# A change to a kernel

A Trainium2 kernel in raw Bass. Each change is traced through the code before it is run; then its result is given, and at the end why.

## The inputs

From the reference program:

~~~python
kernel_name = 'mk_early_fusion_embed_d1_tok_img512_r4_e080c5'
~~~

The reference program's inputs, by name, type and shape:

~~~text
x: float32 [16, 32, 32, 29]
x_txt: int32 [16, 77]
L0_tok_W: float32 [29, 128]
L0_txt_pos_table: float32 [512, 128]
L0_txt_nest_table: float32 [16, 128]
L0_txt_seg_table: float32 [8, 128]
L0_txt_W: float32 [384, 128]
L0_attn_kernel: float32 [24, 128, 64]
L0_attn_head_kernel: float32 [512, 128]
L0_ffn_ln_scale: float32 [128]
L0_ffn_ln_bias: float32 [128]
L0_ffn_shared_in_w: float32 [512, 128]
L0_ffn_shared_out_w: float32 [128, 256]
L0_ffn_shared_out_b: float32 [128]
L0_ffn_expert_in_w: float32 [512, 128]
L0_ffn_expert_out_weight: float32 [8, 128, 256]
L0_ffn_expert_out_bias: float32 [8, 128]
L0_ffn_group_gate_w: float32 [2, 128]
L0_ffn_expert_gate_w: float32 [8, 128]
L0_ffn_group_bias: float32 [2]
L0_ffn_expert_bias: float32 [8]
~~~

## The kernel

This version passes the check below. Parts that the changes do not touch are left out, as marked.

~~~python
from contextlib import ExitStack
import numpy as np
import concourse.bass as bass
from concourse import mybir
from concourse.alu_op_type import AluOpType as ALU
F32 = mybir.dt.float32
F32R = mybir.dt.float32r
I32 = mybir.dt.int32
ACT = mybir.ActivationFunctionType
AX = mybir.AxisListType
P = 128
B, HW, F = 16, 1024, 29
TXT = 77
T = HW + TXT
TP = T + 1
IMG = HW // P
NT = IMG + 1
TW = NT * P
D = 128
H, DH = 8, 64
PAIRS = H // 2
CHUNK = 368
CHUNKS = [(0, CHUNK), (CHUNK, CHUNK), (2 * CHUNK, TP - 2 * CHUNK)]
NC = len(CHUNKS)
STEPS = NC * NT
ALL = PAIRS * STEPS
GW = 3 * P
E, EG, HID = 8, 4, 256
KC = HID // P
HALF = H * DH // 2
EPS = 1e-5
NEST, SEG = 16, 8
LANES = 4
SB = 3
NP = 3
PROJ = [4 + j for j in range(NT)]
STATS, TURN, GATE, WEIGHTS = 13, 18, 22, 25
EMBED = 59
MAXROW = 23
STORE = 102
PAUSE = ("pause",)
DIV = 4
def rows(t):
    return P if t < IMG else TXT
def queries(j):
    return P if j < IMG else TP - IMG * P
LOAD = {"v": (48, 0, 36), "qk": (48, 95, 130), "max": (16, 50, 0), "maxrow": (10, 50, 0), "sum": (65, 0, 36),
        "proj": (88, 20, 0), "turn1": (30, 50, 50), "turn2": (30, 0, 50), "gate": (60, 180, 0),
        "count": (30, 0, 50), "up": (48, 60, 20), "upx": (48, 60, 36), "shared": (66, 20, 0),
        "expert": (135, 155, 0), "turnx": (20, 0, 40), "embed": (90, 70, 0)}
STEP = (130, 0, 70)
JOB = {"invert": 63, "scale": 45, "split": 50, "statistics": 90, "moments": 130, "rank": 200, "weights": 200}
EVEN_MAX, EVEN_V, EVEN_POST = (0, 1, 0), (1, 0, 0), (1, 0.5, 0)
def projections(p):
    return [("qk", p, "kq"[n % 2], n // 2) for n in range(2 * NC)]
def maxima(p):
    units, first_need, seen = [], {}, set()
    for n in range(1, 2 * NC):
        c0, cw = CHUNKS[(n - 1) // 2]
        new = [("max", p, i, j, c) for i in range(2) for j in range(NT) for c in range(n // 2 + 1)
               if j * P + queries(j) <= c0 + cw and (i, j, c) not in seen]
        seen |= {u[2:] for u in new}
        first_need[new[0]] = projections(p)[0 if n == 1 else n:n + 1]
        units += new
    return units, first_need
def load(u):
    return LOAD["upx" if u[0] == "up" and u[2:] == (1, u[3], 1) else u[0]]
def plan(attn, post, prep):
    at = [[] for _ in range(ALL)]
    used = [list(STEP) if attn else [0, 0, 0] for _ in range(ALL)]
    def job(s, name):
        used[s][1] += JOB[name]
    def put(s, u):
        at[s].append(u)
        used[s] = [a + b for a, b in zip(used[s], load(u))]
        if u[0] == "sum":
            for part in range(DIV):
                job(s + 1 + part, "invert")
            job(s + 1 + DIV, "scale")
        if load(u) == LOAD["upx"]:
            job(s + 2, "split")
    def fill(units, first, last, weights):
        def weighted(loads):
            return sum(w * x for w, x in zip(weights, loads))
        def place(level):
            s, backlog, places = first, 0, []
            for u in units:
                while s <= last and (u == PAUSE or weighted(used[s]) + backlog >= level):
                    backlog = max(0, backlog + weighted(used[s]) - level)
                    s += 1
                    if u == PAUSE:
                        break
                if s > last:
                    return None
                if u != PAUSE:
                    places.append((s, u))
                    backlog += weighted(load(u))
            return places
        level = 50
        while place(level) is None:
            level += 2
        for s, u in place(level):
            put(s, u)
    if attn:
        for q in range(PAIRS * NC - 1):
            put(NT * (q + 1) + 2, ("sum", q))
    if post:
        put(1, ("sum", PAIRS * NC - 1))
        for j in range(NT):
            put(PROJ[j], ("proj", j))
        for g in range(3):
            job(PROJ[3 * g + 2] + 1, "statistics")
            put(TURN + g, ("turn2", g))
        job(STATS, "moments")
        put(GATE, ("gate",))
        job(GATE + 1, "rank")
        job(WEIGHTS, "weights")
        put(WEIGHTS + 2, ("count",))
    if prep:
        put(EMBED, ("turnx",))
        for g in range(2):
            put(EMBED + 1 + g, ("embed", g))
        for g in range(2):
            job(EMBED + 2 + g, "statistics")
        job(EMBED + 4, "moments")
        for g in range(3):
            put(EMBED + 11 + g, ("turn1", g))
    for p in range(PAIRS):
        if (attn and p < PAIRS - 1) or (prep and p == PAIRS - 1):
            nxt = (p + 1) % PAIRS
# ... lines 131 to 139 left out
        units = []
# ... lines 141 to 147 left out
class Segment:
    def __init__(self, attn, post, prep, before):
        self.attn, self.post, self.prep = attn, post, prep
        self.ends = post
        self.at = plan(attn, post, prep)
        self.before = before
# ... lines 154 to 156 left out
        for units in self.at:
# ... lines 158 to 163 left out
    def after(self, times):
        return [b + times * u for b, u in zip(self.before, self.uses)]
    def value(self, it, u):
        k = self.bank[u]
        return it * self.uses[k] + self.before[k] + self.order[u]
def fusion_kernel(nc, x, x_txt, tok_w, pos, nest, seg, txt_w, attn_w, head_w, ln_scale, ln_bias,
                  sh_in, sh_out, sh_out_b, ex_in, ex_out, ex_out_b, group_w, expert_w,
                  group_b, expert_b, pe_table, out):
    ctx = ExitStack()
    text_dram = nc.dram_tensor("text_rows", (B, TXT, D), F32, kind="Internal").ap()
    resid_dram = nc.dram_tensor("resid_rows", (B, P, NT * D), F32, kind="Internal").ap()
    def sb(stack, name, shape, dt=F32):
        return stack.enter_context(nc.sbuf_tensor(name, shape, dt))
    def sem(name):
        return ctx.enter_context(nc.semaphore(name))
    scores = ctx.enter_context(nc.psum_tensor("scores", [P, SB, 512], F32))
    o_ps = ctx.enter_context(nc.psum_tensor("o_ps", [P, 512], F32))
    work = ctx.enter_context(nc.psum_tensor("work", [P, LANES, 512], F32))
# ... lines 182 to 187 left out
    wo = sb(ctx, "wo", [P, PAIRS, D])
# ... lines 189 to 208 left out
    with ExitStack() as tmp:
# ... lines 210 to 235 left out
        N_ZEROED = 4
        @block.gpsimd
        def _(pool):
            nc.gpsimd.memset(ident[:], 0.0).then_inc(s_pool, 1)
            pool.wait_ge(s_pool, 1)
            nc.gpsimd.affine_select(out=ident[:], in_=ident[:], compare_op=ALU.not_equal, fill=1.0,
                                    base=0, pattern=[[-1, P]], channel_multiplier=1).then_inc(s_pool, 1)
            nc.gpsimd.iota(iota_e[:], pattern=[[1, NEST]], base=0, channel_multiplier=0,
                           allow_small_or_imprecise_dtypes=True).then_inc(s_pool, 1)
        @block.sync
        def _(sp):
# ... lines 247 to 257 left out
            sp.dma_start(attn_raw[:], attn_w.rearrange("a p n -> p a n")).then_inc(raw_loaded, 16)
            sp.dma_start(wo[:], head_w.rearrange("(a p) n -> p a n", p=P)).then_inc(raw_loaded, 16)
            sp.dma_start(ln_cols[:, 0:1], ln_scale.rearrange("(p a) -> p a", a=1)).then_inc(raw_loaded, 16)
            sp.dma_start(ln_cols[:, 1:2], ln_bias.rearrange("(p a) -> p a", a=1)).then_inc(raw_loaded, 16)
# ... lines 262 to 277 left out
        NG = len(groups)
# ... lines 279 to 311 left out
        @block.scalar
        def _(act):
            act.wait_ge(raw_loaded, 16 * 28)
            v = attn_raw[:].rearrange("p (h w) n -> p w h n", w=3)
            nc.scalar.copy(wqk_hi[:, 0], v[:, 0])
            nc.scalar.copy(wqk_hi[:, 1], v[:, 1])
            nc.scalar.copy(wv_hi[:].rearrange("p (h n) -> p h n", h=H), v[:, 2]).then_inc(s_hi, 1)
            for g, group in enumerate(groups):
                act.wait_ge(s_turned, 12 + g)
                w = work[:, g % LANES, :]
                if g < 2:
                    nc.scalar.copy(up_hi[:, g].rearrange("p a n -> p (a n)"), w).then_inc(s_hi, 1)
                    continue
                for i in range(len(group)):
# ... lines 326 to 331 left out
        def _(dve):
# ... lines 333 to 338 left out
            def then(ins):
                done[0] += 1
                ins.then_inc(chain, 1)
                dve.wait_ge(chain, done[0])
            dve.wait_ge(loaded, 16)
            dve.wait_ge(zeroed, N_ZEROED)
# ... lines 345 to 384 left out
            for g in range(4):
                dve.wait_ge(s_turned, 8 + g)
                nc.vector.tensor_tensor(text_h[:, 4 * g:4 * g + 4, :],
                                        work[0:TXT, g, :].rearrange("p (a b) -> p a b", a=4),
                                        base[:].unsqueeze(1).broadcast_to((TXT, 4, D)), ALU.add).then_inc(s_taken, 1)
            for g, group in enumerate(groups):
                dve.wait_ge(s_hi, 2 + g)
                w = work[:, g % LANES, :]
                if g < 2:
                    nc.vector.tensor_tensor(up_lo[:, g].rearrange("p a n -> p (a n)"), w,
                                            up_hi[:, g].rearrange("p a n -> p (a n)"), ALU.subtract).then_inc(s_taken, 1)
                    continue
                for i in range(len(group)):
                    m = 4 * (g - 2) + i
                    e, k = m // KC, m % KC
# ... lines 400 to 407 left out
            nc.vector.tensor_tensor(wv_lo[:].rearrange("p (h n) -> p h n", h=H), v[:, 2],
                                    wv_hi[:].rearrange("p (h n) -> p h n", h=H), ALU.subtract)
    yt_hi = sb(ctx, "yt_hi", [P, TW], F32R)
    yt_lo = sb(ctx, "yt_lo", [P, TW], F32R)
    q_a = [[sb(ctx, f"q_a{r}{i}", [P, TP], F32R) for i in range(2)] for r in range(2)]
    k_a = [[sb(ctx, f"k_a{r}{i}", [P, TP], F32R) for i in range(2)] for r in range(2)]
    q_b = [[sb(ctx, f"q_b{r}{i}", [P, TP], F32R) for i in range(2)] for r in range(2)]
    k_b = [[sb(ctx, f"k_b{r}{i}", [P, TP], F32R) for i in range(2)] for r in range(2)]
    values = sb(ctx, "values", [P, NT, H * DH])
    probs = sb(ctx, "probs", [P, NP, 2, CHUNK])
    sums = sb(ctx, "sums", [P, 2, 2, CHUNK])
    heads_t = sb(ctx, "heads_t", [P, PAIRS, TW])
    part_max = sb(ctx, "part_max", [P, 2 * NT, NC])
    neg_max = sb(ctx, "neg_max", [P, 2 * NT])
    max_rows = sb(ctx, "max_rows", [2 * NT, P], F32R)
    h_in = sb(ctx, "h_in", [P, NT, D])
    h_out = sb(ctx, "h_out", [P, NT, D])
    normed = sb(ctx, "normed", [P, NT * D])
    x_t = normed[:, 0:2 * P]
    counts = sb(ctx, "counts", [P, 12, 32])
    counts_t = sb(ctx, "counts_t", [P, 3 * P])
    flat_hi = sb(ctx, "flat_hi", [P, GW], F32R)
    flat_lo = sb(ctx, "flat_lo", [P, GW], F32R)
    hid = sb(ctx, "hid", [P, 2, KC, GW])
    hid_hi = sb(ctx, "hid_hi", [P, KC, GW], F32R)
# ... lines 433 to 440 left out
    rstd = [sb(ctx, f"rstd_{n}", [P, NT]) for n in range(2)]
    shift = [sb(ctx, f"shift_{n}", [P, NT]) for n in range(2)]
    logits = sb(ctx, "logits", [P, NT, 2 + E])
    g_on = sb(ctx, "g_on", [P, 2, NT])
    e_sel = sb(ctx, "e_sel", [P, NT, EG])
    e_tmp = sb(ctx, "e_tmp", [P, NT, EG])
    e_exp = sb(ctx, "e_exp", [P, NT, EG])
    e_max = sb(ctx, "e_max", [P, NT])
    rank = sb(ctx, "rank", [P, NT, EG])
    beats = sb(ctx, "beats", [P, 3, NT, 3])
    four = sb(ctx, "four", [P, EG])
    den = sb(ctx, "den", [P, 2, NT])
    comb = sb(ctx, "comb", [P, NT, E])
    filled = [sem(f"work_filled{k}") for k in range(LANES)]
    drained = [sem(f"work_drained{k}") for k in range(LANES)]
    x_loaded = sem("x_loaded")
    seeded = sem("seeded")
    resid_stored = sem("resid_stored")
    resid_loaded = sem("resid_loaded")
    out_stored = sem("out_stored")
    max_loaded = sem("max_loaded")
    scores_ready = sem("scores_ready")
    probs_ready = sem("probs_ready")
    probs_used = sem("probs_used")
    sums_done = sem("sums_done")
    heads_out = sem("heads_out")
    heads_scaled = sem("heads_scaled")
    qk_hi = sem("qk_hi")
# ... lines 469 to 484 left out
    PREPARED = 2
# ... lines 486 to 493 left out
    epi = Segment(False, True, False, last.after(1))
    def wait(eng, s, v):
        if not isinstance(v, int) or v > 0:
            eng.wait_ge(s, v)
    def wait_filled(eng, seg, it, u):
        wait(eng, filled[seg.bank[u]], seg.value(it, u))
    def wait_drained(eng, seg, it, *units):
        for k in range(LANES):
            of_bank = [u for u in units if seg.bank[u] == k]
            if of_bank:
                wait(eng, drained[k], seg.value(it, max(of_bank, key=seg.order.get)))
    def wait_bank(eng, seg, it, u, *needed):
        wait(eng, drained[seg.bank[u]], seg.value(it, u) - 1)
        wait_drained(eng, seg, it, *[n for n in needed if seg.bank[n] != seg.bank[u]])
    def run(eng, step):
        def iteration(seg, it, b):
            for s in range(ALL):
                step(seg, it, b, s)
        iteration(pro, 0, -1)
        iteration(first, 0, 0)
        with eng.Fori(1, B - 1) as b:
            iteration(loop, b - 1, b)
        iteration(last, 0, B - 1)
        iteration(epi, 0, B)
    def cut(s):
        return s // STEPS, s % STEPS // NT, s % NT
    def summed(s):
        return (NT - 1) * (s // NT) + max(s % NT, 1)
    block = ctx.enter_context(nc.Block())
    @block.tensor
    def _(pe):
        def needs(u):
            if u in (("v", 0, 0), ("qk", 0, "k", 0)):
                return [("turn1", g) for g in range(3)]
            if u[0] == "max":
                return max_needs.get(u, [])
            if u[0] == "gate":
                return [("turn2", g) for g in range(3)]
            if u[0] == "shared":
                return [("up", u[1] // 3, 0, k, 1) for k in range(KC)] + [("count",)]
            if u[0] == "embed":
                return [("turnx",)]
            return []
        def unit(seg, it, b, u):
            k, kind = seg.bank[u], u[0]
# ... lines 539 to 553 left out
            elif kind == "max":
                _, p, i, j, c = u
                c0, cw = CHUNKS[c]
                n = queries(j)
                mm = nc.tensor.matmul(w[0:n, 0:cw], q_a[p % 2][i][:, j * P:j * P + n],
                                      k_a[p % 2][i][:, c0:c0 + cw], start=True, stop=True)
            elif kind == "maxrow":
                pe.wait_ge(max_ready, PAIRS * b + (u[1] - 1) % PAIRS + 2)
                mm = nc.tensor.transpose(w[0:2 * NT, 0:P], neg_max[:], ident[:])
            elif kind == "sum":
                q = u[1]
                bb = b - 1 if q == PAIRS * NC - 1 else b
                pe.wait_ge(sums_done, (NT - 1) * (PAIRS * NC * bb + q + 1))
                cw = CHUNKS[q % NC][1]
                for i in range(2):
                    mm = nc.tensor.matmul(w[64 * i:64 * i + 64, 0:cw], ones[:], sums[:, q % 2, i, 0:cw],
                                          start=True, stop=True)
            elif kind == "proj":
                j = u[1]
                if j == 0:
                    pe.wait_ge(heads_scaled, PAIRS * NC * b - 1)
                if (j + 1) * P > CHUNKS[-1][0] and j * P <= CHUNKS[-1][0]:
                    pe.wait_ge(heads_scaled, PAIRS * NC * b)
                for p in range(PAIRS):
                    mm = nc.tensor.matmul(w[:, 0:D], heads_t[:, p, j * P:(j + 1) * P], wo[:, p, :],
                                          start=(p == 0), stop=(p == PAIRS - 1))
            elif kind in ("turn1", "turn2"):
                g, n = u[1], int(kind == "turn2")
                item = b - 1 if n else b + 1
                pe.wait_ge(norm_ready[n], NT * item + 3 * g + 3)
                for j in range(3):
                    mm = nc.tensor.transpose(w[:, j * P:(j + 1) * P],
                                             normed[:, (3 * g + j) * P:(3 * g + j + 1) * P], ident[:])
            elif kind == "gate":
                for j in range(NT):
                    mm = nc.tensor.matmul(w[:, j * (2 + E):(j + 1) * (2 + E)], normed[:, j * P:(j + 1) * P],
                                          gate_w[:], start=True, stop=True)
            elif kind == "count":
                pe.wait_ge(counted, b)
                for g in range(3):
                    mm = nc.tensor.transpose(w[:, g * P:(g + 1) * P],
                                             counts[:, 4 * g:4 * g + 4, :].rearrange("p a n -> p (a n)"), ident[:])
            elif kind == "up":
# ... lines 597 to 618 left out
            elif kind == "turnx":
# ... lines 620 to 622 left out
                for g in range(2):
                    mm = nc.tensor.transpose(w[:, g * P:(g + 1) * P],
                                             counts[:, 4 * g:4 * g + 4, :].rearrange("p a n -> p (a n)"), ident[:])
            elif kind == "embed":
                g = u[1]
                mm = nc.tensor.matmul(w, x_t[:, g * P:(g + 1) * P], tok_blocks[:].rearrange("p a n -> p (a n)"),
                                      start=True, stop=True)
            mm.then_inc(filled[k], 1)
        def score(seg, b, s):
            p, c, t = cut(s)
            if s % STEPS == 0:
                pe.wait_ge(max_loaded, 64 * (PAIRS * b + p + 1))
            c0, cw = CHUNKS[c]
            n = rows(t)
            for i in range(2):
                h = 2 * s + i
                wait(pe, probs_ready, 2 * ALL * b + h - SB + 1)
                o = scores[0:n, h % SB, 0:cw]
                nc.tensor.matmul(o, k_a[p % 2][i][:, t * P:t * P + n], q_a[p % 2][i][:, c0:c0 + cw],
                                 start=True, stop=False)
                nc.tensor.matmul(o, k_b[p % 2][i][:, t * P:t * P + n], q_b[p % 2][i][:, c0:c0 + cw],
                                 start=False, stop=True).then_inc(scores_ready, 1)
        def weigh(seg, it, b, s):
            p, c, t = cut(s)
            pe.wait_ge(probs_ready, 2 * (ALL * b + s + 1))
            if s == 0:
                for k in range(LANES):
                    wait(pe, drained[k], it * seg.uses[k] + seg.before[k])
            if s == ALL // 2:
                wait_drained(pe, seg, it, *[("v", 1, j) for j in range(NT)])
            if t == 0:
                wait(pe, heads_out, PAIRS * NC * b + s // NT)
            cw, n = CHUNKS[c][1], rows(t)
            for i in range(2):
                h = 2 * p + i
                mm = nc.tensor.matmul(o_ps[64 * i:64 * i + 64, 0:cw], values[0:n, t, h * DH:(h + 1) * DH],
                                      probs[0:n, s % NP, i, 0:cw], start=(t == 0), stop=(t == NT - 1))
            mm.then_inc(probs_used, 1)
        def step(seg, it, b, s):
            units = seg.at[s]
            if seg.attn:
                score(seg, b, s)
            if s == 0 and seg.ends:
                weigh(seg, it, b - 1, ALL - 1)
            if seg.attn and s > 0:
                early = len(units) // 2 if s % NT else 0
                for u in units[:early]:
                    unit(seg, it, b, u)
                units = units[early:]
                weigh(seg, it, b, s - 1)
            for u in units:
                unit(seg, it, b, u)
        pe.wait_ge(prepared, PREPARED)
        run(pe, step)
    @block.scalar
    def _(act):
        def unit(seg, it, b, u):
            k, kind = seg.bank[u], u[0]
            w = work[:, k, :]
            if kind not in ("v", "qk", "sum", "turn1", "turn2", "count", "up", "turnx") or (kind == "up" and u[4]):
                return
            wait_filled(act, seg, it, u)
            if kind == "v":
                _, half, j = u
                wait(act, probs_used, ALL * b if half else ALL * b + ALL // 2)
                nc.scalar.copy(values[:, j, half * HALF:(half + 1) * HALF], w[:, 0:HALF]).then_inc(drained[k], 1)
            elif kind == "qk":
                _, p, what, c = u
                c0, cw = CHUNKS[c]
                for i in range(2):
                    src = w[64 * i:64 * i + 64, 0:cw]
                    a, z = (k_a, k_a) if what == "k" else (q_a, q_b)
                    nc.scalar.copy(a[p % 2][i][0:64, c0:c0 + cw], src)
                    o = 64 if what == "k" else 0
                    nc.scalar.copy(z[p % 2][i][o:o + 64, c0:c0 + cw], src).then_inc(qk_hi, 1)
            elif kind == "sum":
                q = u[1]
                cw = CHUNKS[q % NC][1]
                nc.scalar.copy(sums[:, q % 2, 0, 0:cw], w[:, 0:cw]).then_inc(drained[k], 1)
            elif kind == "turn1":
                g = u[1]
                nc.scalar.copy(yt_hi[:, g * GW:(g + 1) * GW], w[:, 0:GW]).then_inc(yt_hi_ready, 1)
            elif kind == "turn2":
                g = u[1]
                nc.scalar.activation(normed[:, g * GW:(g + 1) * GW], w[:, 0:GW], ACT.Identity,
                                     bias=ln_cols[:, 1:2], scale=ln_cols[:, 0:1]).then_inc(drained[k], 1)
            elif kind == "count":
                nc.scalar.copy(counts_t[:], w[:, 0:3 * P]).then_inc(drained[k], 1)
            elif kind == "turnx":
                nc.scalar.copy(x_t, w[:, 0:2 * P]).then_inc(drained[k], 1)
            elif kind == "up":
                _, c, path, k2, half = u
                nc.scalar.activation(hid[:, path, k2, :], w[:, 0:GW], ACT.Tanh, scale=0.5).then_inc(tanh_ready, 1)
        def normalise(n, item, src, g):
            act.wait_ge(shift_ready[n], item + 1)
            for j in range(3 * g, 3 * g + 3):
                nc.scalar.activation(normed[:, j * D:(j + 1) * D], src[:, j, :], ACT.Identity,
                                     bias=shift[n][:, j:j + 1], scale=rstd[n][:, j:j + 1]).then_inc(norm_ready[n], 1)
        def heads(seg, it, b, q):
            act.wait_ge(probs_used, ALL * b + NT * (q + 1))
            if q < NC and seg.post:
                wait_filled(act, seg, it, ("proj", 3 * q + 2))
            c0, cw = CHUNKS[q % NC]
            nc.scalar.copy(heads_t[:, q // NC, c0:c0 + cw], o_ps[:, 0:cw]).then_inc(heads_out, 1)
        def step(seg, it, b, s):
            if seg.attn:
                p, c, t = cut(s)
                wait(act, probs_used, ALL * b + s - NP + 1)
                if not isinstance(b, int) or b > 0 or s >= NP:
                    wait(act, sums_done, (NT - 1) * PAIRS * NC * b + summed(s - NP))
                cw, n = CHUNKS[c][1], rows(t)
                for i in range(2):
                    h = 2 * s + i
                    act.wait_ge(scores_ready, 2 * ALL * b + h + 1)
                    nc.scalar.activation(probs[0:n, s % NP, i, 0:cw], scores[0:n, h % SB, 0:cw], ACT.Exp,
                                         scale=DH ** -0.5).then_inc(probs_ready, 1)
                if t == 0 and s > 0:
                    heads(seg, it, b, s // NT - 1)
            if s == 0 and seg.ends:
                heads(seg, it, b - 1, PAIRS * NC - 1)
            if seg.post and s == GATE + 2:
                act.wait_ge(sel_ready, b)
                nc.scalar.activation(e_exp[:], e_sel[:], ACT.Exp).then_inc(sel_exp, 1)
            for u in seg.at[s]:
                unit(seg, it, b, u)
            if seg.post and TURN - 2 <= s <= TURN:
                normalise(1, b - 1, h_out, s - TURN + 2)
            if seg.prep and EMBED + 8 <= s <= EMBED + 10:
                normalise(0, b + 1, h_in, s - EMBED - 8)
            for u in seg.at[s - 1] if s > 0 else []:
                if load(u) == LOAD["upx"]:
                    wait_drained(act, seg, it, u)
                    nc.scalar.copy(hid_hi[:, u[3], :], hid[:, 1, u[3], :]).then_inc(hid_hi_ready, 1)
        act.wait_ge(prepared, PREPARED)
        run(act, step)
    @block.vector
    def _(dve):
        done = [0]
        inverted = {}
        def then(ins):
            done[0] += 1
            ins.then_inc(s_chain, 1)
            dve.wait_ge(s_chain, done[0])
        def unit(seg, it, b, u):
            k, kind = seg.bank[u], u[0]
# ... lines 768 to 794 left out
            elif kind == "maxrow":
                wait(dve, max_loaded, 64 * (PAIRS * b + (u[1] - 1) % PAIRS + 1))
                nc.vector.tensor_copy(max_rows[:], w[0:2 * NT, 0:P]).then_inc(drained[k], 1)
            elif kind == "proj":
                j = u[1]
                dve.wait_ge(resid_loaded, 16 * b)
                nc.vector.tensor_tensor(h_out[:, j, :], w[:, 0:D], h_out[:, j, :], ALU.add).then_inc(drained[k], 1)
            elif kind == "turn1":
                g = u[1]
# ... lines 804 to 806 left out
            elif kind == "gate":
                nc.vector.tensor_tensor(logits[:], w[:, 0:NT * (2 + E)].rearrange("p (a n) -> p a n", a=NT),
                                        gate_b[:].unsqueeze(1).broadcast_to((P, NT, 2 + E)),
                                        ALU.add).then_inc(drained[k], 1)
                wait_drained(dve, seg, it, u)
                choose_group()
# ... lines 813 to 825 left out
            elif kind == "shared":
                t = u[1]
                nc.vector.tensor_tensor(h_out[:, t, :], w[:, 0:D], h_out[:, t, :], ALU.add).then_inc(drained[k], 1)
            elif kind == "expert":
                _, t, g = u
                wait_drained(dve, seg, it, ("expert", t, 0) if g else ("shared", t))
                o = h_out[:, t, :]
                for e in range(EG):
# ... lines 834 to 839 left out
            elif kind == "embed":
                g = u[1]
                wait(dve, seeded, 32 * (b + 2))
                o = h_in[:, 4 * g:4 * g + 4, :].rearrange("p a n -> p (a n)")
                nc.vector.tensor_tensor(o, w, o, ALU.add).then_inc(drained[k], 1)
        def divide(seg, it, b, q, part):
            n = PAIRS * NC * (b - 1 if q == PAIRS * NC - 1 else b) + q
            c0, cw = CHUNKS[q % NC]
            inverse = sums[:, q % 2, 0, :]
            if part == 0:
                wait_drained(dve, seg, it, ("sum", q))
            if part < DIV:
                cols = slice(part * CHUNK // DIV, min((part + 1) * CHUNK // DIV, cw))
                done[0] += 1
                nc.vector.reciprocal(inverse[:, cols], inverse[:, cols]).then_inc(s_chain, 1)
                inverted[q] = done[0]
            else:
                dve.wait_ge(s_chain, inverted[q])
                dve.wait_ge(heads_out, n + 1)
                o = heads_t[:, q // NC, c0:c0 + cw]
                nc.vector.tensor_tensor(o, inverse[:, 0:cw], o, ALU.mult).then_inc(heads_scaled, 1)
        def split_flat(seg, it, c):
            wait_drained(dve, seg, it, ("turn2", c))
            src = normed[:, c * GW:(c + 1) * GW]
            then(nc.vector.tensor_copy(flat_hi[:], src))
            nc.vector.tensor_tensor(flat_lo[:], src, flat_hi[:], ALU.subtract).then_inc(flat_split, 1)
        def statistics(src, tiles):
            for j in tiles:
                ins = nc.vector.bn_stats(stats[:, j, :], src[:, j, :])
            return ins
        def moments(n):
            nc.vector.tensor_tensor(mean2[:], stats[:, :, 1], stats[:, :, 4], ALU.add)
            nc.vector.tensor_tensor(msq[:], stats[:, :, 2], stats[:, :, 5], ALU.add)
            then(nc.vector.tensor_tensor(mdiff[:], stats[:, :, 1], stats[:, :, 4], ALU.subtract))
            nc.vector.tensor_scalar(neg_mean[n][:], mean2[:], -0.5, None, ALU.mult)
            then(nc.vector.scalar_tensor_tensor(out=mdiff[:], in0=mdiff[:], scalar=0.25, in1=mdiff[:],
                                                op0=ALU.mult, op1=ALU.mult))
            ins = nc.vector.scalar_tensor_tensor(out=var[n][:], in0=msq[:], scalar=1.0 / D, in1=mdiff[:],
                                                 op0=ALU.mult, op1=ALU.add)
            then(ins)
            scale, eps = (1.0 + EPS, EPS * EPS) if n else (1.0, EPS)
            nc.vector.tensor_scalar(var[n][:], var[n][:], scale, eps, ALU.mult, ALU.add).then_inc(var_ready[n], 1)
        def choose_group():
            nc.vector.tensor_tensor(g_on[:, 0, :], logits[:, :, 0], logits[:, :, 1], ALU.is_ge)
            then(nc.vector.tensor_tensor(g_on[:, 1, :], logits[:, :, 1], logits[:, :, 0], ALU.is_gt))
            for g, o in ((0, e_tmp), (1, e_sel)):
                ins = nc.vector.tensor_tensor(o[:], logits[:, :, 2 + g * EG:2 + (g + 1) * EG],
                                              g_on[:, g, :].unsqueeze(2).broadcast_to((P, NT, EG)), ALU.mult)
            then(ins)
            then(nc.vector.tensor_tensor(e_sel[:], e_sel[:], e_tmp[:], ALU.add))
            then(nc.vector.tensor_reduce(e_max[:], e_sel[:], AX.X, ALU.max))
        def rank_experts():
            for d in (1, 2, 3):
                nc.vector.tensor_tensor(beats[:, d - 1, :, 0:EG - d], e_sel[:, :, d:], e_sel[:, :, 0:EG - d], ALU.is_gt)
            then(nc.vector.tensor_copy(rank[:], four[:].unsqueeze(1).broadcast_to((P, NT, EG))))
            nc.vector.tensor_tensor(e_sel[:], e_sel[:], e_max[:].unsqueeze(2).broadcast_to((P, NT, EG)),
                                    ALU.subtract).then_inc(sel_ready, 1)
            for d in (1, 2, 3):
                m = beats[:, d - 1, :, 0:EG - d]
                then(nc.vector.tensor_tensor(rank[:, :, 0:EG - d], rank[:, :, 0:EG - d], m, ALU.add))
                then(nc.vector.tensor_tensor(rank[:, :, d:], rank[:, :, d:], m, ALU.subtract))
            then(nc.vector.tensor_scalar(rank[:], rank[:], 1.5, None, ALU.is_lt))
# ... lines 902 to 919 left out
        def step(seg, it, b, s):
            if s == 0:
                if done[0]:
                    nc.vector.sem_clear(s_chain)
                done[0] = 0
            for u in seg.at[s - 2] if s > 1 else []:
                if load(u) == LOAD["upx"]:
                    _, c, _, k2, _ = u
                    dve.wait_ge(hid_hi_ready, 3 * KC * (b - 1) + KC * c + k2 + 1)
                    nc.vector.tensor_tensor(hid_lo[:, k2, :], hid[:, 1, k2, :], hid_hi[:, k2, :],
                                            ALU.subtract).then_inc(hid_split, 1)
            for u in seg.at[s]:
                unit(seg, it, b, u)
            for part in range(DIV + 1):
                for u in seg.at[s - 1 - part] if s > part else []:
                    if u[0] == "sum":
                        divide(seg, it, b, u[1], part)
            if seg.post:
                for g in range(3):
                    if s == PROJ[3 * g + 2] + 1:
                        wait_drained(dve, seg, it, *[("proj", j) for j in range(3 * g, 3 * g + 3)])
                        then(statistics(h_out, range(3 * g, 3 * g + 3)))
                if s == STATS:
                    moments(1)
                if s == TURN + 3:
                    split_flat(seg, it, 0)
                if s == GATE + 1:
                    rank_experts()
                if s == WEIGHTS:
                    weights(b)
            if seg.prep:
                for g in range(2):
                    if s == EMBED + 2 + g:
                        wait_drained(dve, seg, it, ("embed", g))
                        then(statistics(h_in, range(4 * g, 4 * g + 4 + g)))
                if s == EMBED + 4:
                    moments(0)
        nc.vector.sem_clear(s_chain)
        nc.vector.memset(counts[:], 0.0)
        nc.vector.memset(h_in[:, IMG, :], 0.0).then_inc(cleared, 1)
        for r in range(2):
            for i in range(2):
                then(nc.vector.memset(k_b[r][i][64:128, :].bitcast(F32), 0.0))
                nc.vector.memset(k_b[r][i][64:65, :].bitcast(F32), 1.0)
        nc.vector.memset(heads_t[:, :, TP:], 0.0)
        nc.vector.memset(part_max[:], 0.0)
        nc.vector.memset(minus_half[:], -0.5)
        nc.vector.memset(four[:, 0:1], 0.0)
        nc.vector.memset(four[:, 1:2], 1.0)
        nc.vector.memset(four[:, 2:3], 2.0)
        nc.vector.memset(four[:, 3:4], 3.0).then_inc(prepared, 1)
        dve.wait_ge(prepared, PREPARED)
        run(dve, step)
    @block.gpsimd
    def _(pool):
        def root(n, item):
            pool.wait_ge(var_ready[n], item + 1)
            nc.gpsimd.tensor_tensor(rstd[n][:], var[n][:], minus_half[:], ALU.pow).then_inc(rstd_ready[n], 1)
            pool.wait_ge(rstd_ready[n], item + 1)
            nc.gpsimd.tensor_tensor(shift[n][:], neg_mean[n][:], rstd[n][:], ALU.mult).then_inc(shift_ready[n], 1)
        def step(seg, it, b, s):
            if seg.post and s == STATS:
                root(1, b - 1)
            if seg.prep and s == EMBED + 4:
                root(0, b + 1)
            if not seg.attn:
                return
            p, c, t = cut(s)
            if t == 0:
                return
            q = s // NT
            cw, n = CHUNKS[c][1], rows(t)
            pool.wait_ge(probs_ready, 2 * (ALL * b + s + 1))
            acc = sums[0:n, q % 2, :, 0:cw]
            if t == 1:
                if not isinstance(b, int) or b > 0 or q >= 2:
                    pool.wait_ge(heads_scaled, PAIRS * NC * b + q - 1)
                nc.gpsimd.tensor_tensor(acc, probs[:, (s - 1) % NP, :, 0:cw], probs[:, s % NP, :, 0:cw],
                                        ALU.add).then_inc(sums_done, 1)
            else:
                pool.wait_ge(sums_done, (NT - 1) * (PAIRS * NC * b + q) + t - 1)
                nc.gpsimd.tensor_tensor(acc, acc, probs[0:n, s % NP, :, 0:cw], ALU.add).then_inc(sums_done, 1)
        for r in range(2):
            for i in range(2):
                ins = nc.gpsimd.memset(q_b[r][i][64:128, :].bitcast(F32), 0.0)
        ins.then_inc(prepared, 1)
        pool.wait_ge(prepared, PREPARED)
        run(pool, step)
    @block.sync
    def _(sp):
        def wait_then(sem_wait, *args):
            sem_wait(*args)
            sp.sem_inc(sp_passed, 1)
        x_rows = x.rearrange("b h w f -> b (h w) f").rearrange("b (p j) f -> b p j f", j=IMG)
        out_img = out[:, 0:HW, :].rearrange("b (p j) d -> b p j d", j=IMG)
        def seed(n):
            sp.dma_start(h_in[:, 0:IMG, :], pe_table.rearrange("(p j) d -> p j d", j=IMG)).then_inc(seeded, 16)
            sp.dma_start(h_in[0:TXT, IMG, :], text_dram[n]).then_inc(seeded, 16)
        def step(seg, it, b, s):
            if seg.post and s == 0:
                wait_then(sp.wait_ge, resid_stored, 16 * b)
                sp.dma_start(h_out[:].rearrange("p a n -> p (a n)"), resid_dram[b - 1]).then_inc(resid_loaded, 16)
            if seg.prep and s == 30:
                if seg.post:
                    wait_then(wait_drained, sp, seg, it, ("count",))
                sp.dma_start(counts[:, 0:IMG, 0:F], x_rows[b + 1]).then_inc(x_loaded, 16)
                wait_then(wait, sp, norm_ready[0], NT * (b + 1))
                seed(b + 1)
            if seg.prep and s == EMBED + 3:
                wait_then(wait_drained, sp, seg, it, ("embed", 1))
                sp.dma_start(resid_dram[b + 1], h_in[:].rearrange("p a n -> p (a n)")).then_inc(resid_stored, 16)
                wait_then(sp.wait_ge, resid_stored, 16 * (b + 2))
            for u in seg.at[s]:
                if u[0] == "maxrow":
                    wait_then(wait_drained, sp, seg, it, u)
                    for i in range(2):
                        row = q_b[u[1] % 2][i][64:65, :].bitcast(F32)
                        r = i * NT
                        sp.dma_start(row[:, 0:HW].rearrange("p (a n) -> p a n", a=IMG),
                                     max_rows[r:r + IMG, :].bitcast(F32)).then_inc(max_loaded, 16)
                        sp.dma_start(row[:, HW:TP], max_rows[r + IMG:r + NT, 0:TP - HW].bitcast(F32)).then_inc(max_loaded, 16)
            if seg.post and s == STORE:
                wait_then(wait_drained, sp, seg, it, ("expert", NT - 1, 1))
                sp.dma_start(out_img[b - 1], h_out[:, 0:IMG, :]).then_inc(out_stored, 16)
                sp.dma_start(out[b - 1, HW:T, :], h_out[0:TXT, IMG, :]).then_inc(out_stored, 16)
                wait_then(sp.wait_ge, out_stored, 32 * b)
# ... lines 1046 to 1048 left out
_INS = ['x', 'x_txt', 'L0_tok_W', 'L0_txt_pos_table', 'L0_txt_nest_table', 'L0_txt_seg_table', 'L0_txt_W',
# ... lines 1050 to 1053 left out
def position_table():
    position = np.arange(HW, dtype=np.float32)[:, None]
    div_term = np.exp(np.arange(0, D, 2, dtype=np.float32) * np.float32(-np.log(10000.0) / D))
    table = np.zeros((HW, D), dtype=np.float32)
    table[:, 0::2] = np.sin(position * div_term)
    table[:, 1::2] = np.cos(position * div_term)
    return table
def kernel(**inputs):
# ... lines 1062 to 1065 left out
    for name in _INS + ["pe_table"]:
        a = np.ascontiguousarray(inputs[name] if name in inputs else position_table())
        arrays[f"in_{name}_dram"] = a
        args.append(nc.dram_tensor(f"in_{name}_dram", a.shape, mybir.dt.from_np(a.dtype), kind="ExternalInput").ap())
    args.append(nc.dram_tensor("out_0_dram", (B, T, D), F32, kind="ExternalOutput").ap())
# ... lines 1071 to 1074 left out
~~~

## The check

Each version is built for the chip and then run in the instruction-level simulator with its race detector on. The run must end, and the outputs must be finite and agree with the reference within bounds. A version can fail by a data race, a semaphore race, a deadlock, NaN or inf, wrong values, a read of memory that it has not written, or a refusal by the build. The simulator fills memory that was never written with NaN and refuses most reads of bytes that still belong to an earlier tile.

## Change 1, to the kernel above

~~~diff
--- before.py
+++ after.py
@@ -32,7 +32,8 @@
 NEST, SEG = 16, 8
 LANES = 4
 SB = 3
-NP = 3
+NP = 5
+GROUP = 3
 PROJ = [4 + j for j in range(NT)]
 STATS, TURN, GATE, WEIGHTS = 13, 18, 22, 25
 EMBED = 59
@@ -48,7 +49,8 @@
         "proj": (88, 20, 0), "turn1": (30, 50, 50), "turn2": (30, 0, 50), "gate": (60, 180, 0),
         "count": (30, 0, 50), "up": (48, 60, 20), "upx": (48, 60, 36), "shared": (66, 20, 0),
         "expert": (135, 155, 0), "turnx": (20, 0, 40), "embed": (90, 70, 0)}
-STEP = (130, 0, 70)
+SCORE = (66, 0, 70)
+WEIGH = (240, 0, 0)
 JOB = {"invert": 63, "scale": 45, "split": 50, "statistics": 90, "moments": 130, "rank": 200, "weights": 200}
 EVEN_MAX, EVEN_V, EVEN_POST = (0, 1, 0), (1, 0, 0), (1, 0.5, 0)
 def projections(p):
@@ -67,7 +69,10 @@
     return LOAD["upx" if u[0] == "up" and u[2:] == (1, u[3], 1) else u[0]]
 def plan(attn, post, prep):
     at = [[] for _ in range(ALL)]
-    used = [list(STEP) if attn else [0, 0, 0] for _ in range(ALL)]
+    used = [list(SCORE) if attn else [0, 0, 0] for _ in range(ALL)]
+    for s in range(0, ALL, GROUP):
+        if attn:
+            used[s] = [a + w for a, w in zip(used[s], WEIGH)]
     def job(s, name):
         used[s][1] += JOB[name]
     def put(s, u):
@@ -103,7 +108,7 @@
             put(s, u)
     if attn:
         for q in range(PAIRS * NC - 1):
-            put(NT * (q + 1) + 2, ("sum", q))
+            put(NT * (q + 1) + 3, ("sum", q))
     if post:
         put(1, ("sum", PAIRS * NC - 1))
         for j in range(NT):
@@ -416,11 +421,11 @@
     values = sb(ctx, "values", [P, NT, H * DH])
     probs = sb(ctx, "probs", [P, NP, 2, CHUNK])
     sums = sb(ctx, "sums", [P, 2, 2, CHUNK])
-    heads_t = sb(ctx, "heads_t", [P, PAIRS, TW])
+    heads_t = sb(ctx, "heads_t", [P, (PAIRS - 1) * TP + TW])
     part_max = sb(ctx, "part_max", [P, 2 * NT, NC])
     neg_max = sb(ctx, "neg_max", [P, 2 * NT])
     max_rows = sb(ctx, "max_rows", [2 * NT, P], F32R)
-    h_in = sb(ctx, "h_in", [P, NT, D])
+    h_in = heads_t[:, (PAIRS - 1) * TP:].rearrange("p (a n) -> p a n", a=NT)
     h_out = sb(ctx, "h_out", [P, NT, D])
     normed = sb(ctx, "normed", [P, NT * D])
     x_t = normed[:, 0:2 * P]
@@ -447,7 +452,7 @@
     e_exp = sb(ctx, "e_exp", [P, NT, EG])
     e_max = sb(ctx, "e_max", [P, NT])
     rank = sb(ctx, "rank", [P, NT, EG])
-    beats = sb(ctx, "beats", [P, 3, NT, 3])
+    beats = logits[:].rearrange("p a n -> p (a n)")[:, 0:9 * NT].rearrange("p (d a n) -> p d a n", d=3, a=NT)
     four = sb(ctx, "four", [P, EG])
     den = sb(ctx, "den", [P, 2, NT])
     comb = sb(ctx, "comb", [P, NT, E])
@@ -575,7 +580,7 @@
                 if (j + 1) * P > CHUNKS[-1][0] and j * P <= CHUNKS[-1][0]:
                     pe.wait_ge(heads_scaled, PAIRS * NC * b)
                 for p in range(PAIRS):
-                    mm = nc.tensor.matmul(w[:, 0:D], heads_t[:, p, j * P:(j + 1) * P], wo[:, p, :],
+                    mm = nc.tensor.matmul(w[:, 0:D], heads_t[:, p * TP + j * P:p * TP + (j + 1) * P], wo[:, p, :],
                                           start=(p == 0), stop=(p == PAIRS - 1))
             elif kind in ("turn1", "turn2"):
                 g, n = u[1], int(kind == "turn2")
@@ -642,7 +647,7 @@
                                  start=True, stop=False)
                 nc.tensor.matmul(o, k_b[p % 2][i][:, t * P:t * P + n], q_b[p % 2][i][:, c0:c0 + cw],
                                  start=False, stop=True).then_inc(scores_ready, 1)
-        def weigh(seg, it, b, s):
+        def weigh_one(seg, it, b, s):
             p, c, t = cut(s)
             pe.wait_ge(probs_ready, 2 * (ALL * b + s + 1))
             if s == 0:
@@ -658,18 +663,21 @@
                 mm = nc.tensor.matmul(o_ps[64 * i:64 * i + 64, 0:cw], values[0:n, t, h * DH:(h + 1) * DH],
                                       probs[0:n, s % NP, i, 0:cw], start=(t == 0), stop=(t == NT - 1))
             mm.then_inc(probs_used, 1)
+        def weigh(seg, it, b, s):
+            for done in range(s - GROUP, s):
+                weigh_one(seg, it, b, done)
         def step(seg, it, b, s):
             units = seg.at[s]
             if seg.attn:
                 score(seg, b, s)
             if s == 0 and seg.ends:
-                weigh(seg, it, b - 1, ALL - 1)
-            if seg.attn and s > 0:
-                early = len(units) // 2 if s % NT else 0
+                weigh(seg, it, b - 1, ALL)
+            if seg.attn and s > 0 and s % GROUP == 0:
+                early = len(units) // 2
                 for u in units[:early]:
                     unit(seg, it, b, u)
                 units = units[early:]
-                weigh(seg, it, b, s - 1)
+                weigh(seg, it, b, s)
             for u in units:
                 unit(seg, it, b, u)
         pe.wait_ge(prepared, PREPARED)
@@ -722,8 +730,10 @@
             act.wait_ge(probs_used, ALL * b + NT * (q + 1))
             if q < NC and seg.post:
                 wait_filled(act, seg, it, ("proj", 3 * q + 2))
+            if q == (PAIRS - 1) * NC and seg.prep:
+                act.wait_ge(resid_stored, 16 * (b + 2))
             c0, cw = CHUNKS[q % NC]
-            nc.scalar.copy(heads_t[:, q // NC, c0:c0 + cw], o_ps[:, 0:cw]).then_inc(heads_out, 1)
+            nc.scalar.copy(heads_t[:, q // NC * TP + c0:q // NC * TP + c0 + cw], o_ps[:, 0:cw]).then_inc(heads_out, 1)
         def step(seg, it, b, s):
             if seg.attn:
                 p, c, t = cut(s)
@@ -736,9 +746,9 @@
                     act.wait_ge(scores_ready, 2 * ALL * b + h + 1)
                     nc.scalar.activation(probs[0:n, s % NP, i, 0:cw], scores[0:n, h % SB, 0:cw], ACT.Exp,
                                          scale=DH ** -0.5).then_inc(probs_ready, 1)
-                if t == 0 and s > 0:
+                if t == 1 and s > 1:
                     heads(seg, it, b, s // NT - 1)
-            if s == 0 and seg.ends:
+            if s == 1 and seg.ends:
                 heads(seg, it, b - 1, PAIRS * NC - 1)
             if seg.post and s == GATE + 2:
                 act.wait_ge(sel_ready, b)
@@ -856,7 +866,7 @@
             else:
                 dve.wait_ge(s_chain, inverted[q])
                 dve.wait_ge(heads_out, n + 1)
-                o = heads_t[:, q // NC, c0:c0 + cw]
+                o = heads_t[:, q // NC * TP + c0:q // NC * TP + c0 + cw]
                 nc.vector.tensor_tensor(o, inverse[:, 0:cw], o, ALU.mult).then_inc(heads_scaled, 1)
         def split_flat(seg, it, c):
             wait_drained(dve, seg, it, ("turn2", c))
@@ -961,7 +971,6 @@
             for i in range(2):
                 then(nc.vector.memset(k_b[r][i][64:128, :].bitcast(F32), 0.0))
                 nc.vector.memset(k_b[r][i][64:65, :].bitcast(F32), 1.0)
-        nc.vector.memset(heads_t[:, :, TP:], 0.0)
         nc.vector.memset(part_max[:], 0.0)
         nc.vector.memset(minus_half[:], -0.5)
         nc.vector.memset(four[:, 0:1], 0.0)
@@ -1024,10 +1033,12 @@
                     wait_then(wait_drained, sp, seg, it, ("count",))
                 sp.dma_start(counts[:, 0:IMG, 0:F], x_rows[b + 1]).then_inc(x_loaded, 16)
                 wait_then(wait, sp, norm_ready[0], NT * (b + 1))
+                if seg.post:
+                    wait_then(wait_drained, sp, seg, it, ("proj", NT - 1))
                 seed(b + 1)
             if seg.prep and s == EMBED + 3:
                 wait_then(wait_drained, sp, seg, it, ("embed", 1))
-                sp.dma_start(resid_dram[b + 1], h_in[:].rearrange("p a n -> p (a n)")).then_inc(resid_stored, 16)
+                sp.dma_start(resid_dram[b + 1], h_in.rearrange("p a n -> p (a n)")).then_inc(resid_stored, 16)
                 wait_then(sp.wait_ge, resid_stored, 16 * (b + 2))
             for u in seg.at[s]:
                 if u[0] == "maxrow":
~~~

### Trace

1. Hunks in order.
 - `NP` 3→5 and new `GROUP = 3`: the `probs` slots.
 - `STEP` split into `SCORE` and `WEIGH`; `used` loads in `plan`.
 - `sum` q moves to step 9(q+1)+3.
 - `heads_t` becomes flat, [P, 3·1102+1152 = 4458]; `h_in` becomes a view of its columns 3306..4457.
 - `beats` becomes a view of 81 of the 90 `logits` elements.
 - `proj` operand at pitch TP.
 - `weigh_one` runs in groups of three; `early` now also applies at t = 0.
 - `heads` gets a `resid_stored` wait, the new pitch, and moves to t == 1.
 - `divide` index; the `heads_t` memset is removed.
 - SP waits for `proj` 8 before `seed`; `h_in` is indexed as an AP.

2. Space. `probs` grows by 2·2·368·4 = 5888 bytes per partition. `heads_t` goes from 18432 to 17832 bytes, `h_in` gives back 4608 and `beats` 324. The net is +356 bytes. The total cannot be formed from the printed lines.

3. Score/exp/weigh cycle. Exp of step s waits `probs_used` ≥ 108b+s-4.
 - s = 5: needs 1; PE step 3 has given 3.
 - s = 3k+1: needs 3k-3, given by PE step 3k-3.
 - s = 3k+2: needs 3k-2, given by PE step 3k, whose last `weigh_one` needs probs of step 3k-1 only.
 - `score(3k)` with i=1 needs `probs_ready` 6k-1, from exp of step 3k-1.
 - Item edge: exp 107 needs 103, and PE step 105 gives 105. Exp 0 of the next item needs 104, also there. At step 0, `weigh(seg, it, b - 1, ALL)` runs 105..107.
 No cycle appears. Slot s%5 is rewritten only after step s-5 was weighed.

4. Pool's use of `probs`. ACT waits for `summed(s - NP)`. For s = 0 in a later item, `summed(-5)` = -8+4 = -4, so the count is 96b-4; step 103 of the former item is sum 88+4 = 92. Equal. For b = 0 the wait starts at s = 5, where `summed(0)` = 1, the sum that reads slots 0 and 1.

5. `o_ps`. ACT `heads` q runs at step 9(q+1)+1 and waits for `probs_used` 9(q+1), reached in PE step 9(q+1). `weigh_one` with t = 0 runs three steps later and waits `heads_out` ≥ 12b+s//9. For s = 0 of item b that is 12b, given at ACT step 1 by `if s == 1 and seg.ends`. In the epilogue step 1 exists as well. Ordered in both directions.

6. Can early units at t = 0 block? ACT at step 9m does exp, then its units; `heads` is no longer in that step. Exp 9m needs only 9m-4 weighed. Early units therefore wait on drains that do not need the weigh behind them. In a step 9m+1, `heads` waits for PE step 9m, which needs nothing from ACT step 9m+1. `proj` 5 at step 9 waits `heads_scaled` 12b, produced in DVE step 6. `turn2` 0 at step 18 needs ACT step 16, `count` at 27 needs DVE 25, and `turn1` 2 at 72 needs ACT 69. All are earlier steps.

7. `values`. `("v",0,0)` needs `turn1`, placed at 70..72, by which time `probs_used` 54 is met. Half 1 waits for 108b, given by the step-0 weigh. `weigh_one` at 54 keeps its wait for the half-1 drains.

8. `sum` at +3. q = 10 goes to step 99+3 = 102, with its last part at 107. Does `inverted[q]` cross the `sem_clear` of step 0? No: 102+1+4 = 107 is the last step. q = 11 keeps steps 1..6. `proj` 0 needs 12b-1, reached at DVE 107. Pool's q waits for 12b+q-1; for q = 1 that is 12b, DVE step 6 against Pool step 10. The double buffer `sums[q % 2]` stays guarded.

9. New overlap between pairs. `proj` 8 reads p·1102+1024 to p·1102+1152, that is 50 columns into pair p+1, and for p = 3 ends at exactly 4458. The extra columns are stationary columns, so they reach only output rows 78..127, which the out DMA (`h_out[0:TXT, IMG, :]`) drops. Written? Pairs 1..3 have their first chunk by then. The last 50 columns are `h_in[:, 8, 78:128]`, from the memset and the seed. They are finite. Overwriting pair 1 at ACT step 37 follows the `wait_filled` on `proj` 8 at step 28 (q = 2), so the overhang read is ordered too, and the removed zero fill has no remaining reader.

10. `h_in` over pair 3. In iteration b:
 - seed(b+1) at SP step 30, after `("proj", NT - 1)` is drained; that covers the PE reads, and through `heads_scaled` the ACT and DVE writes.
 - Embed at 60, 61; store at 62; normalise at 67..69; pair 3 is written from step 91.
 The ACT write waits `resid_stored` ≥ 16(b+2), and items 0..b+1 make b+2 stores. DVE's statistics precede `var_ready`, then `shift_ready`, for which ACT waited. ACT's own reads precede `turn1`, whose fills ACT waits for. Segment `first` has no `proj`, and pair 3 is unwritten at its step 30. `last` has no prep, and the wait in the last loop trip covered its item.

11. Stale rows. The memset of `h_in[:, IMG, :]` happens once, while heads of pair 3 now write columns 0..77 of tile 8 on all partitions, and the seed refills only 77 rows. From item 2 on, row 77 (pad token 1101) is no longer zero. Who reads it? Keys in `score` use `rows(8)` = 77, so it is not in the sum or in `weigh_one`. The `max` matmul takes columns to c0+cw = 1102; if the reduce over them keeps the pad key, it can raise the row maximum. That would be a common shift in softmax. The pad row is layer-normalised like any token, so its scores have ordinary size and exp should not underflow. The rows are finite, and their variance is not negative.

12. `beats` over `logits`. `choose_group` reads `logits`, then several `then` waits pass before `rank_experts` writes at GATE+1. The next `gate` write comes an item later on the same engine. The body of `weights` is left out; among the printed lines nobody reads `logits` after `choose_group`. The view splits 81 contiguous elements as 3·9·3, legal for VectorE in SBUF.

13. Placement by `fill`. Loads only choose steps; order is kept and `PAUSE` forces a step, independent of level. The ranges are left out (plan lines). Since `place` refuses anything beyond `last`, units cannot pass their bounds. `sp_passed` gets one more increment per loop trip; no printed line waits on it.

14. Weighing. No printed line yields a fault. The riskiest new access is the seed DMA into pair 3's bytes, closed by `wait_then(wait_drained, sp, seg, it, ("proj", NT - 1))`, with its counterpart `act.wait_ge(resid_stored, 16 * (b + 2))`. What stays open is the unseen `weights` body and the 356 bytes. The forecast is a pass.

Verdict before the run: it passes the check (chance of passing: 84 in 100).

### Result

The version failed with a data race.

~~~text
RaceCondition: Single-core race (core 0)
WRITE(probs) without proper synchronization with prior op READ(probs) which is PE instruction #1207, but this WRITE is only synchronized with PE instructions through #1204.
Prior Instruction I-2286 :  PE Matmult wait:S[probs_ready]>=R[PE_tmp_2283] out=[dt.float32@o_ps_set:[[512, 64], [1, 366]]] in=[dt.float32@probs_set:[[3680, 128], [1, 366]], dt.float32@values_set+3456:[[4608, 128], [1, 64]]] start_tensor_calc=False stop_tensor_calc=False tile_size=(128, 64) tile_position=(0, 0) 
Current Instruction I-8961 : ACT Activation wait:S[scores_ready]>=R[Activation_tmp_8958] out=[dt.float32@probs_set:[[3680, 128], [1, 368]]] in=[dt.float32@scores_set:[[1536, 128], [1, 368]], 0, 0.125, 0] func=ActivationFunctionType.Exp  update:S[probs_ready]++1
~~~

## Trying a fix

The prior read is the weigh matmul of step 105: 366 columns give chunk 2, and `values` offset 3456 = 6·512 + 384 gives t = 6, head 6, so p = 3 and s = 81 + 18 + 6. It reads slot 105 % 5 = 0. The write is a 368-column Exp into slot 0: step 0 of a following item. Its wait, 108b - 4 on `probs_used`, covers steps 0..103 of the former item, which fits #1204, two matmuls of step 104 before #1207. Step 3 counted slots through the item edge, but `s % NP` restarts there, and 108 % 5 = 3. `NP = 5` set this off. `NP` must divide 108, as 3 did. Four does, covers `GROUP` plus one, and takes less space than six; `SB` and the modulo-2 buffers already divide their counts.

~~~diff
--- before.py
+++ after.py
@@ -33,5 +33,5 @@
 LANES = 4
 SB = 3
-NP = 5
+NP = 4
 GROUP = 3
 PROJ = [4 + j for j in range(NT)]
~~~

With four slots, 108 % 4 = 0, so step 0 follows step 104 in slot 0 and its wait becomes 108b - 3, which counts step 104; the `sums_done` wait shifts alike. The new risk is a deadlock: Exp 3k+1 now needs 3k-2, given by PE step 3k. That weigh needs only probabilities through 3k-1, and its printed early units need nothing from ACT step 3k+1. Space shrinks by 2944 bytes. Left-out waits or a hidden second race remain possible. Chance of passing: 85 in 100.

The patched version passed the check.

The run confirms that four slots close the race in the simulator; the patched version was not run on a chip. The fault is cured. Given up is one slot: the `probs_used` wait of Exp 3k+1 now names the weighs of PE step 3k, not of step 3k-3. "`NP` must divide 108" is too strong, since waits that name each slot's true last reader would also do. Other hunks were not tested alone. The try's reading of #1204 was wrong: at step 0, `score(seg, b, s)` stands directly before the weigh of step 105, so #1204 fits the i = 0 score matmul that increments `scores_ready`, for which this Exp waits, and #1205 and #1206 fit the two i = 1 score matmuls. The matmuls of step 104 are issued earlier, in PE step 105.

## Why change 1 failed

A wait derived from `NP` protects a slot only if step s - `NP`, counted through the item edge, is the last earlier step that used that slot, or a step after it; the formula and `s % NP` show this. Before the change, 108 % 3 = 0 held that. Pool was exposed too: at step 0 `sums_done` asked 96b-4, step 105's sum being 96b-2. A chip is open to harm: the Trainium skill's architecture overview says engines run independently, ordered by semaphores.

The trace in hindsight. Step 3 fell short at "Exp 0 of the next item needs 104, also there." The count is right, but the step tested only whether the wait could be met, and assumed that the wait named the slot's last reader. Its closing sentence, "Slot s%5 is rewritten only after step s-5 was weighed", protects the slot inside an item, but not at step 0 of the next. Listing the last slots of an item (103→3, 104→4, 105→0, 106→1, 107→2) beside the next item's 0, 1, 2 shows the mismatch from `ALL`, `NP` and `s % NP`.

Step 4 repeated the error: "step 103 of the former item is sum 88+4 = 92. Equal." The arithmetic is right, but step 103 used slot 3, whereas the slot 0 reader, step 105, is sum 94. Step 14's "No printed line yields a fault." is false, since `ALL`, `NP`, `s % NP` and the two waits are printed. It then ranked the `seed` DMA as the riskiest access, although the reuse of slots at the item edge had not been checked against each slot's last reader. The patched version makes both counts name the right step: 108b-3 and 96b-3 at step 0 belong to step 104, which then shares slot 0.

To carry over. When the depth of a ring changes and its index restarts per loop trip, check that the depth divides the steps per trip. Otherwise compute for the first steps of a trip which earlier step last used that slot, and compare its count with the wait of every reader's semaphore.
